# A change to a kernel

A Trainium2 kernel in raw Bass. Each change is traced through the code before it is run; then its result is given, and at the end why.

## The inputs

From the reference program:

~~~python
kernel_name = 'mk_adj_preln_d2_adj_r2_2c888b'
_drawn_inputs = setup_inputs
def setup_inputs(seed: int=0):
    np.random.seed(seed)
    _w = jnp.asarray
    def _rec_inputs():
        import jax
        import jax.numpy as jnp
        _gk = jax.random.key(seed)
        x = -0.001003 + 1 * jax.random.normal(jax.random.fold_in(_gk, 1), (6144, 128), jnp.float32)
        _a = jax.random.bernoulli(jax.random.fold_in(_gk, 2), 0.000325521, (6144, 6144))
        adj = _a.astype(jnp.int32)
        return (x, adj)
    x, adj = _rec_inputs()
    def _L0_gnn_setup():
        import jax, jax.numpy as jnp
        import numpy as np
        M = 6144
        N = 6144
        D = 128
        TEMPERATURE = 0.07
        NEG_PAD = jnp.float32(-2 ** 32 + 1)
        key = jax.random.key(seed)
        k1, k2, k3, k4 = jax.random.split(key, 4)
        xx_anchor = jax.random.normal(k1, (M, D), dtype=jnp.float32)
        inp = jax.random.normal(k2, (N, D), dtype=jnp.float32)
        adj = (jax.random.uniform(k3, (M, N)) < 0.002).astype(jnp.int32)
        limit = jnp.sqrt(6.0 / (D + D)).astype(jnp.float32)
        weight = jax.random.uniform(k4, (D, D), minval=-limit, maxval=limit, dtype=jnp.float32)
        return {'xx_anchor': xx_anchor, 'input': inp, 'adj': adj, 'weight': weight}
    _L0_gnn_all = _L0_gnn_setup()
    _L0_gnn_in = {k: v for k, v in _L0_gnn_all.items() if k in ('input', 'weight')}
    del _L0_gnn_all
    def _L1_gnn_setup():
        import jax, jax.numpy as jnp
        import numpy as np
        N = 4096
        IN = 128
        OUT = 128
        THR = 0.0001
        ALPHA = 0.2
        NEG = -1000000000.0
        key = jax.random.key(seed)
        k1, k2, k3, k4 = jax.random.split(key, 4)
        inp = jax.random.normal(k1, (N, IN), jnp.float32)
        W = jax.random.normal(k2, (IN, OUT), jnp.float32) * (1.414 * np.sqrt(2.0 / (IN + OUT)))
        a = jax.random.normal(k3, (2 * OUT, 1), jnp.float32) * (1.414 * np.sqrt(2.0 / (2 * OUT + 1)))
        adj = jax.random.randint(k4, (N, N), 0, 2, jnp.int32)
        return {'input': inp, 'W': W, 'a': a, 'adj': adj, 'M': N}
    _L1_gnn_all = _L1_gnn_setup()
    _L1_gnn_in = {k: v for k, v in _L1_gnn_all.items() if k in ('W', 'a')}
    del _L1_gnn_all
    return {'x': x, 'adj': adj, 'L0_gnn_input': _L0_gnn_in['input'], 'L0_gnn_weight': _L0_gnn_in['weight'], 'L1_gnn_W': _L1_gnn_in['W'], 'L1_gnn_a': _L1_gnn_in['a']}
def setup_inputs(seed=0):
    import zlib
    import numpy as np
    out = dict(_drawn_inputs(seed))
    spreads = {}
    factors = {}
    for name, (base, spread) in spreads.items():
        noise = np.random.default_rng([zlib.crc32(name.encode()), seed]).standard_normal(out[name].shape)
        drawn = base * np.exp(spread * noise) if base else spread * noise
        out[name] = jnp.asarray(drawn.astype(out[name].dtype))
    for name, factor in factors.items():
        out[name] = (out[name] * factor).astype(out[name].dtype)
    return out
~~~

## The kernel

This version passes the check below. Parts that the changes do not touch are left out, as marked.

~~~python
import concourse.bass as bass
from concourse import mybir
import itertools
from contextlib import ExitStack
F32 = mybir.dt.float32
BF16 = mybir.dt.bfloat16
I32 = mybir.dt.int32
U32 = mybir.dt.uint32
U8 = mybir.dt.uint8
F8 = mybir.dt.float8e4
ALU = mybir.AluOpType
ACT = mybir.ActivationFunctionType
AX = mybir.AxisListType.X
P = 128
# ... lines 15 to 18 left out
THR = 0.0001
# ... lines 20 to 24 left out
        self.eng, self.sem, self.n = eng, sem, 0
# ... lines 26 to 39 left out
    for _ in range(4):
# ... lines 41 to 44 left out
def dense_path(nc, x, adj, inp, w0, w1, a, out):
    N, D = x.shape
    T = N // P
    C = 512
    NC = N // C
    Q = C // P
# ... lines 51 to 54 left out
    with ExitStack() as ctx:
        def sb(name, shape, dt=F32):
            return ctx.enter_context(nc.sbuf_tensor("d_" + name, shape, dt))
        def sem(name):
            return ctx.enter_context(nc.semaphore("d_" + name))
        x_all = sb("x_all", [P, T, D])
# ... lines 61 to 64 left out
        adj_sb = sb("adj", [P, N], I32)
# ... lines 66 to 71 left out
        ident = sb("ident", [P, P])
# ... lines 73 to 82 left out
        src_all = sb("src_all", [P, T])
# ... lines 84 to 88 left out
        top = sb("top", [P, 1])
# ... lines 90 to 103 left out
        with nc.Block() as block:
            @block.sync
            def _(sp):
                sp.dma_start(x_all[:], x_v).then_inc(loaded, 16)
                sp.dma_start(values[:], inp_v).then_inc(loaded, 16)
                sp.dma_start(w_sb[:, 0, :], w0).then_inc(loaded, 16)
                sp.dma_start(w_sb[:, 1, :], w1).then_inc(loaded, 16)
                sp.dma_start(a_sb[:], a_v, allow_slow_non_contiguous=True).then_inc(loaded, 16)
                sp.wait_ge(loaded, 80)
            @block.gpsimd
            def _(pool):
                pool.memset(ident[:], 0.0).then_inc(ident_z, 1)
                pool.memset(ones[:], 1.0).then_inc(ones_r, 1)
                pool.memset(zero_c[:], 0.0)
                pool.wait_ge(ident_z, 1)
                pool.affine_select(out=ident[:], in_=ident[:], compare_op=ALU.not_equal, fill=1.0, base=0,
                                   pattern=[[-1, P]], channel_multiplier=1).then_inc(ident_r, 1)
            @block.vector
            def _(dve):
                dve.wait_ge(loaded, 80)
                dve.wait_ge(ones_r, 1)
                nc.vector.tensor_scalar(a_dst_b[:], ones[:], a_sb[:, 1:2], None, ALU.mult).then_inc(bcast_r, 1)
            @block.scalar
            def _(act):
                act.wait_ge(ident_r, 1)
            @block.tensor
            def _(pe):
                pe.wait_ge(ident_r, 1)
# ... lines 132 to 138 left out
        with nc.Block() as block:
            key_loaded, key_turned, key_kept = sem("key_loaded"), sem("key_turned"), sem("key_kept")
            @block.sync
            def _(sp):
                sp.sem_inc(key_turned, 1)
                with sp.Fori(0, T) as t:
                    sp.wait_ge(key_turned, t + 1)
                    sp.dma_start(key_in[:], inp_v[:, t, :]).then_inc(key_loaded, 16)
            @block.tensor
            def _(pe):
                pe.wait_ge(ident_r, 1)
                pe.sem_inc(key_kept, 1)
                with pe.Fori(0, T) as t:
                    pe.wait_ge(key_loaded, t * 16 + 16)
                    pe.wait_ge(key_kept, t + 1)
                    nc.tensor.transpose(tp_ps[0][:, 0:P], key_in[:], ident[:]).then_inc(key_turned, 1)
            @block.scalar
            def _(act):
                with act.Fori(0, T) as t:
                    act.wait_ge(key_turned, t + 2)
                    nc.scalar.copy(keys_t[:, bass.ds(t * P, P)], tp_ps[0][:, 0:P]).then_inc(key_kept, 1)
        def attention(layer):
# ... lines 161 to 169 left out
            z_r, e_r, row_done = lsem("z_r"), lsem("e_r"), lsem("row_done")
            with nc.Block() as block:
                @block.sync
                def _(sp):
                    sp.sem_inc(adj_used, 1)
                    with sp.Fori(0, T) as t:
                        sp.wait_ge(adj_used, t + 1)
                        sp.dma_start(adj_sb[:], adj[bass.ds(t * P, P), :]).then_inc(adj_loaded, 16)
                @block.gpsimd
                def _(pool):
                    pool.sem_inc(mixed, 1)
                    with pool.Fori(0, T) as t:
                        pool.wait_ge(mixed, t + 1)
                        pool.sem_inc(pool_step, 1)
                        pool.wait_ge(pool_step, 1)
                        pool.memset(scores[:], NEG if layer else NEG_PAD).then_inc(filled, 1)
                        pool.sem_clear(pool_step)
                @block.vector
                def _(dve):
                    link = Chain(dve, chain)
                    with dve.Fori(0, T) as t:
# ... lines 191 to 222 left out
                        nc.vector.tensor_scalar(scores[:], scores[:], row_max[:], None,
                                                ALU.subtract).then_inc(centred, 1)
# ... lines 225 to 238 left out
                        else:
# ... lines 240 to 243 left out
                            dve.wait_ge(e_r, t + 1)
# ... lines 245 to 249 left out
                def _(act):
                    with act.Fori(0, T) as t:
                        if layer == 0:
                            act.wait_ge(hid_turned, t + 1)
                            nc.scalar.copy(hid_t[:], sm_ps[:, 0:P]).then_inc(hid_kept, 1)
                            act.wait_ge(proj_r, t + 1)
                            nc.scalar.copy(proj_t[:], sm_ps[:, P:2 * P]).then_inc(proj_kept, 1)
                        act.wait_ge(centred, t + 1)
                        nc.scalar.activation(scores[:], scores[:], ACT.Exp, bias=zero_c[:],
                                             scale=1.0 if layer else 1.0 / TEMPERATURE,
                                             accum_out=row_sum[:]).then_inc(exp_r, 1)
                        for c in range(NC):
                            act.wait_ge(turned, t * NC + (c + 1))
                            nc.scalar.copy(p_t[:, c % 2, :], tp_ps[c % 2][:]).then_inc(turned_kept, 1)
                        if layer:
                            act.wait_ge(z_r, t + 1)
                            nc.scalar.activation(zneg[:], zneg[:], ACT.Exp, bias=zero_c[:], scale=1.0).then_inc(e_r, 1)
                @block.tensor
                def _(pe):
                    def mix(c):
                        for q in range(Q):
                            k = c * Q + q
                            last = nc.tensor.matmul(out_ps[:, 0:D], p_t[:, c % 2, q * P:(q + 1) * P], values[:, k, :],
                                                    start=(k == 0), stop=(k == T - 1))
                        return last
                    pe.sem_inc(row_done, 1)
                    with pe.Fori(0, T) as t:
                        if layer == 0:
                            pe.wait_ge(hid_r, t + 1)
                            nc.tensor.transpose(sm_ps[:, 0:P], hid[:], ident[:]).then_inc(hid_turned, 1)
                            pe.wait_ge(hid_kept, t + 1)
                            nc.tensor.matmul(sm_ps[:, P:2 * P], w_sb[:, 0, :], hid_t[:],
                                             start=True, stop=True).then_inc(proj_r, 1)
                            pe.wait_ge(proj_kept, t + 1)
                            for c in range(NC):
                                if c >= 2:
                                    pe.wait_ge(score_used, t * NC + (c - 1))
                                nc.tensor.matmul(sc_ps[c % 2][:], proj_t[:], keys_t[:, c * C:(c + 1) * C],
                                                 start=True, stop=True).then_inc(score_r, 1)
                            pe.wait_ge(exp_r, t + 1)
                        else:
                            pe.wait_ge(weights_r, t + 1)
                        pe.wait_ge(row_done, t + 1)
                        for c in range(NC):
                            if c >= 2:
                                pe.wait_ge(turned_kept, t * NC + (c - 1))
                            for q in range(Q):
                                k = c * Q + q
                                last = nc.tensor.transpose(tp_ps[c % 2][:, q * P:(q + 1) * P],
                                                           scores[:, k * P:(k + 1) * P], ident[:])
                            last.then_inc(turned, 1)
                            if c:
                                pe.wait_ge(turned_kept, t * NC + c)
                                mix(c - 1).then_inc(mixed_part, 1)
                        pe.wait_ge(turned_kept, t * NC + NC)
                        mix(NC - 1).then_inc(mixed, 1)
        mixed_part = sem("mixed_part")
        src_now = sb("src_now", [P, 1])
        attention(0)
        hid_r, hid_turned, hid_kept = sem("hid_r"), sem("hid_turned"), sem("hid_kept")
        both_r, both_kept, parts_r, parts_kept = sem("both_r"), sem("both_kept"), sem("parts_r"), sem("parts_kept")
        valid_kept = sem("valid_kept")
        with nc.Block() as block:
            @block.vector
            def _(dve):
                link = Chain(dve, chain)
                with dve.Fori(0, T) as t:
                    layer_norm_relu(link, x_all[:, t, :]).then_inc(hid_r, 1)
                    dve.wait_ge(parts_r, t + 1)
                    link(nc.vector.tensor_scalar(col_valid[:, bass.ds(t * P, P)], out_ps[:, 0:P], 0.0, None,
                                                 ALU.not_equal))
                    dve.sem_inc(valid_kept, 1)
                    link.reset()
            @block.tensor
            def _(pe):
                pe.wait_ge(bcast_r, 1)
                pe.sem_inc(valid_kept, 1)
                with pe.Fori(0, T) as t:
                    pe.wait_ge(hid_r, t + 1)
                    nc.tensor.transpose(tp_ps[0][:, 0:P], hid[:], ident[:]).then_inc(hid_turned, 1)
                    pe.wait_ge(hid_kept, t + 1)
                    nc.tensor.matmul(tp_ps[1][:, 0:P], hid_t[:], w_sb[:, 1, :], start=True, stop=True)
                    nc.tensor.matmul(tp_ps[1][:, P:2 * P], w_sb[:, 1, :], hid_t[:], start=True,
                                     stop=True).then_inc(both_r, 1)
                    pe.wait_ge(both_kept, 2 * t + 2)
                    pe.wait_ge(valid_kept, t + 1)
                    nc.tensor.matmul(sm_ps[:, 0:P], a_dst_b[:], proj_t[:], start=True, stop=True)
                    nc.tensor.matmul(out_ps[:, 0:P], ones[:], proj_t[:], start=True, stop=True)
                    nc.tensor.matmul(sm_ps[:, 2 * P:2 * P + 1], proj_t[:], a_sb[:, 0:1], start=True,
                                     stop=True).then_inc(parts_r, 1)
            @block.scalar
            def _(act):
                with act.Fori(0, T) as t:
                    act.wait_ge(hid_turned, t + 1)
                    nc.scalar.copy(hid_t[:], tp_ps[0][:, 0:P]).then_inc(hid_kept, 1)
                    act.wait_ge(both_r, t + 1)
                    nc.scalar.copy(values[:, t, :], tp_ps[1][:, 0:P]).then_inc(both_kept, 1)
                    nc.scalar.copy(proj_t[:], tp_ps[1][:, P:2 * P]).then_inc(both_kept, 1)
                    act.wait_ge(parts_r, t + 1)
                    nc.scalar.copy(keys_t[:, bass.ds(t * P, P)], sm_ps[:, 0:P]).then_inc(parts_kept, 1)
                    nc.scalar.copy(src_all[:, bass.ds(t, 1)], sm_ps[:, 2 * P:2 * P + 1]).then_inc(parts_kept, 1)
                    act.wait_ge(parts_kept, 2 * t + 2)
        attention(1)
        stored = sem("stored")
        with nc.Block() as block:
            @block.sync
            def _(sp):
                sp.dma_start(out_v, x_all[:]).then_inc(stored, 16)
                sp.wait_ge(stored, 16)
def fast_path(nc, x, adj, inp, w0, w1, a, out, overflow):
    N, D = x.shape
    T = N // P
    B = 4
    SIZES = [B] * (T // B)
    PART = 16
    INP_AT = [8, 12, 16]
    NB = len(SIZES)
    FROM = [sum(SIZES[:b]) for b in range(NB)]
    FOLD = 512
    BLOCKS = N // FOLD
    G = 3
    THIRD = N // G
    TB = THIRD // FOLD
    RING = 5
    SIGNS = 4
# ... lines 375 to 377 left out
    SLOTS = 16
    BG = B * G
    LW = 2 * SLOTS + 1
    LP = LW + 1
    REC = D + 3
# ... lines 383 to 386 left out
    PIECES = 3
    RW = PIECES * SLOTS
    GAP = 512.0
    Q = 8
    NQ = T // Q
    QG = Q * G
    PK = 3 * PIECES + 1
# ... lines 394 to 397 left out
    def rows_of(tensor, b, start=0):
        t0, size = FROM[b] - start, SIZES[b]
        return tensor[t0 * P:(t0 + size) * P, :].rearrange("(p j) d -> p j d", j=size)
# ... lines 401 to 406 left out
    with ctx:
        def sb(name, shape, dt=F32):
            return ctx.enter_context(nc.sbuf_tensor(name, shape, dt))
        def sem(name):
            return ctx.enter_context(nc.semaphore(name))
        def bank(name):
            return ctx.enter_context(nc.psum_tensor(name, [P, 512], F32))
        x_all = sb("x_all", [P, T, D])
        E0 = sb("E0", [P, T, REC])
        arena = sb("arena", [P, RING * THIRD + SIGNS * THIRD // 4 + Q * REC])
# ... lines 417 to 422 left out
        def E(g, first, count):
            if g == 0:
                return E0[:, first:first + count, :]
            at = first * REC if g == 2 else at_E1 + (first - Q) * REC if first >= Q else at_early + first * REC
            return arena[:, at:at + count * REC].rearrange("p (t c) -> p t c", c=REC)
        X_late = arena[:, 0:BG * D].rearrange("p (e d) -> p e d", d=D)
        R_all = sb("R_all", [P, T * G, P], F8)
        RT_all = sb("RT_all", [P, T * G, P], F8)
        ohs_all = sb("ohs_all", [P, T * G, SLOTS], BF16)
        idx_all = sb("idx_all", [P, T * G], U32)
        idx_near = sb("idx_near", [P, T, G], U32)
        src_all = sb("src_all", [P, T])
# ... lines 435 to 439 left out
        lists3 = sb("lists3", [P, 2, B, G, LP], BF16)
# ... lines 441 to 453 left out
        below = sb("below", [P, BG, P], BF16)
# ... lines 455 to 458 left out
        X = sb("X", [P, 2, BG, D])
        no_row = sb("no_row", [P, B, P])
        g_r = sb("g_r", [P, B, D])
        g3 = sb("g3", [P, PIECES, B, D], BF16)
# ... lines 463 to 470 left out
        pick3 = sb("pick3", [P, BG, PIECES, SLOTS], BF16)
        sc = sb("sc", [P, B, SLOTS])
        ex = sb("ex", [P, B, SLOTS])
        mi = sb("mi", [P, B, 2])
        mi_w = sb("mi_w", [P, B, 2])
        mi3 = sb("mi3", [P, B, PIECES, 2], BF16)
        mie = sb("mie", [P, BG, 2])
        d_e = sb("d_e", [P, BG])
        x_e = sb("x_e", [P, BG])
# ... lines 480 to 491 left out
        shift_x = sb("shift_x", [P, T])
        hs = sb("hs", [P, 2, B, REC])
        hs_b = hs[:].rearrange("p q b c -> p (q b c)").bitcast(BF16).rearrange("p (q b c) -> p q b c", q=2, b=B)
        cap = sb("cap", [P, B])
        dst_w = sb("dst_w", [P, B])
# ... lines 497 to 503 stand in the diff
        inp_sum = sb("inp_sum", [P, D])
        tri_lt = sb("tri_lt", [P, P], BF16)
        tri_le = sb("tri_le", [P, P], BF16)
        bits = sb("bits", [P, BLOCKS, P], BF16)
# ... lines 508 to 510 left out
        slot_of = sb("slot_of", [P, BG, SLOTS], BF16)
# ... lines 512 to 515 left out
        w1_t = sb("w1_t", [P, P])
# ... lines 517 to 526 left out
        adj_loaded = [sem(f"adj_loaded{i}") for i in range(RING)]
        x_loaded, w_loaded, inp_loaded = sem("x_loaded"), sem("w_loaded"), sem("inp_loaded")
        key_const, pool_const, pool_chain, chain = sem("key_const"), sem("pool_const"), sem("pool_chain"), sem("chain")
        below_r, R_made, RT_made, lists3_r = sem("below_r"), sem("R_made"), sem("RT_made"), sem("lists3_r")
        act_chain = sem("act_chain")
        wt_r, wt_kept, ws_r, mean_r, init_r = sem("wt_r"), sem("wt_kept"), sem("ws_r"), sem("mean_r"), sem("init_r")
        ws_kept, mean_kept, inp_summed, no_row_r, RT_r = (sem(s) for s in (
            "ws_kept", "mean_kept", "inp_summed", "no_row_r", "RT_r"))
        signed, folded, keys_used = sem("signed"), sem("folded"), sem("keys_used")
        deg_r, pref_r, R_r, lists_r, lists_kept = sem("deg_r"), sem("pref_r"), sem("R_r"), sem("lists_r"), sem("lists_kept")
        idx_r = sem("idx_r")
        X_r = [sem(f"X_r{b}") for b in range(NB)]
        spread_r, spread_used = sem("spread_r"), sem("spread_used")
        so_r, rows_r, centred, ex_r, p_r, pe_r, d_r, exp_e_r, RTp_r = (sem(s) for s in (
            "so_r", "rows_r", "centred", "ex_r", "p_r", "pe_r", "d_r", "exp_e_r", "RTp_r"))
        att_r, ln_r, ln_x_r = sem("att_r"), sem("ln_r"), sem("ln_x_r")
        hid_r, hid_turned, hid_kept, h_r, h_kept, rec_r = (sem(s) for s in (
            "hid_r", "hid_turned", "hid_kept", "h_r", "h_kept", "rec_r"))
        table_stored = [sem("table_stored0"), sem("table_stored1")]
        hx_r, hx_turned, hx_kept, g_made, g_high, g3_r = (sem(s) for s in (
            "hx_r", "hx_turned", "hx_kept", "g_made", "g_high", "g3_r"))
# ... lines 548 to 555 stand in the diff
        def edges(b):
            return bass.ds(FROM[b] * G, SIZES[b] * G)
        def wait(eng, s, value):
            if value > 0:
                eng.wait_ge(s, value)
        def x_of(b):
# ... lines 562 to 564 left out
        p_e = SB[:, 288:288 + BG]
        def shares_of(i):
            return S3[i % 2][:, 256:256 + QG]
# ... lines 568 to 571 left out
        def quads(bank_):
            return bank_[:].rearrange("p (b m) -> p b m", b=B)
        X_flat = X[:].rearrange("p q e d -> p (q e d)")
        def late(start):
            return X_flat[:, start:start + B * D].rearrange("p (b d) -> p b d", d=D)
# ... lines 577 to 591 stand in the diff
        nval, sm2 = code_f[:, 80:80 + Q], code_f[:, 96:96 + Q]
# ... lines 593 to 598 stand in the diff
        def halves(j):
            return [b for b in range(NB) if FROM[b] // B == j]
        def rows4(j):
            return bass.ds(j * B, B)
        def rows8(i):
            return bass.ds(i * Q, Q)
        def edges8(i):
            return bass.ds(i * QG, QG)
        with nc.Block() as block:
            @block.sync
            def _(sp):
                def store(b):
                    sp.wait_ge(rec_r, b + 1)
                    sp.dma_start(table_of(b), hs[:, b % 2, 0:SIZES[b], :]).then_inc(table_stored[b % 2], 16)
                for n in range(NB):
                    for u in range(SIZES[n]):
                        for third in range(G):
                            load = (FROM[n] + u) * G + third
                            wait(sp, signed, load - RING + 1)
                            sp.dma_start(ring[:, load % RING, :],
                                         rows_of(adj, n)[:, u, third * THIRD:(third + 1) * THIRD]
                                         ).then_inc(adj_loaded[load % RING], 16)
                            if load == RING - 1:
                                sp.dma_start(w_sb[:, 0, :], w0).then_inc(w_loaded, 16)
                                sp.dma_start(w_sb[:, 1, :], w1).then_inc(w_loaded, 16)
                                sp.dma_start(a_sb[:, 0:2], a_v, allow_slow_non_contiguous=True).then_inc(w_loaded, 16)
                            if load == 1:
                                full = (NB - 2) * B
                                sp.dma_start(x_all[:, 0:full, :].rearrange("p (b j) d -> p b j d", j=B),
                                             x[0:full * P, :].rearrange("(b p j) d -> p b j d", p=P, j=B)
                                             ).then_inc(x_loaded, 16)
                                for b in (NB - 2, NB - 1):
                                    sp.dma_start(x_all[:, tiles(b), :], rows_of(x, b)).then_inc(x_loaded, 16)
                            if n >= 4 and u * G + third == 9:
                                store(n - 4)
                            if load in INP_AT:
                                part = bass.ds(INP_AT.index(load) * PART, PART)
                                sp.dma_start(inp_sb[:, part, :], inp_v[:, part, :]).then_inc(inp_loaded, 16)
                for b in range(NB - 4, NB):
                    store(b)
                for q in range(2):
                    sp.wait_ge(table_stored[q], 16 * len(range(q, NB, 2)))
                def own(j):
                    for b in halves(j):
                        at = FROM[b] - j * B
# ... lines 644 to 656 stand in the diff
                link = Chain(pool, pool_chain)
                pool.memset(half_c[:], -0.5)
                pool.memset(bits[:], 0.0)
                pool.memset(key_one[:], 0.0)
                link(pool.memset(key_add[:], 0.0))
                for b in range(BLOCKS):
                    last = pool.affine_select(out=bits[:, b, :], in_=bits[:, b, :], compare_op=ALU.not_equal,
# ... lines 664 to 671 left out
                pool.memset(ident[:], 0.0)
# ... lines 673 to 679 left out
                pool.memset(ident_b[:], 0.0)
                link(pool.memset(zero_c[:], 0.0))
                pool.affine_select(out=ident[:], in_=ident[:], compare_op=ALU.not_equal, fill=1.0, base=0,
# ... lines 683 to 701 left out
                def neighbours(b, first, last):
                    pool.wait_ge(idx_r, b + 1)
                    if b < NB - 1:
                        wait(pool, att_r, b - 1)
# ... lines 706 to 711 left out
                def records(g, first, last):
                    for t in range(first, last):
# ... lines 714 to 716 left out
                        ).then_inc(E_r[g][t // Q], 16)
# ... lines 718 to 756 left out
            def _(act):
                link = Chain(act, act_chain)
                act.wait_ge(key_const, 1)
                def convert(n, c):
                    load = FROM[n] * G + c
                    act.wait_ge(adj_loaded[load % RING], (load // RING + 1) * 16)
                    wait(act, folded, load - SIGNS + 1)
                    nc.scalar.activation(sign[:, load % SIGNS, :], ring[:, load % RING, :], ACT.Sign, bias=half_c[:],
                                         scale=1.0, saturate=False).then_inc(signed, 1)
                def hidden_x(b):
                    act.wait_ge(ln_x_r, (FROM[b] + SIZES[b] - 1) // PART + 1)
                    wait(act, hx_turned, b)
# ... lines 769 to 773 left out
                def keep_turned_x(b):
                    act.wait_ge(hx_turned, b + 1)
                    wait(act, g_made, b)
                    nc.scalar.copy(hx_t[:, 0:SIZES[b]], cols(W0, b)).then_inc(hx_kept, 1)
                def keep_high(b):
                    act.wait_ge(g_made, b + 1)
                    wait(act, spread_r, FROM[b])
                    nc.scalar.copy(g3[:, 0, 0:SIZES[b]], cols(W0, b)).then_inc(g_high, 1)
# ... lines 782 to 795 left out
                def keep_h(b):
                    act.wait_ge(h_r, b + 1)
                    wait(act, table_stored[b % 2], 16 * (b // 2))
                    nc.scalar.copy(hs[:, b % 2, 0:SIZES[b], 0:D], cols(W1, b)).then_inc(h_kept, 1)
# ... lines 800 to 807 left out
                def hidden(b):
                    act.wait_ge(ln_r, b + 1)
                    wait(act, hid_turned, b)
# ... lines 811 to 888 left out
            def _(dve):
# ... lines 890 to 895 left out
                tt, ts, stt = nc.vector.tensor_tensor, nc.vector.tensor_scalar, nc.vector.scalar_tensor_tensor
                copy = nc.vector.tensor_copy
# ... lines 898 to 976 left out
                def record(b):
# ... lines 978 to 984 left out
                    pieces = hs_b[:, q, 0:size]
# ... lines 986 to 989 left out
                    tt(pieces[:, :, 2 * D + 2], dst_w[:, 0:size], pieces[:, :, 2 * D + 1], ALU.subtract).then_inc(rec_r, 1)
# ... lines 991 to 1001 left out
                def pieces_of_scores(b):
                    n_e = SIZES[b] * G
                    s, parts = s_e[:, b % 2, 0:n_e], s3[:, 0:n_e]
# ... lines 1005 to 1009 left out
                    tt(pick3[:, 0:n_e], ohs_all[:, edges(b), :].unsqueeze(2).broadcast_to([P, n_e, PIECES, SLOTS]),
                       parts.unsqueeze(3).broadcast_to([P, n_e, PIECES, SLOTS]), ALU.mult).then_inc(so_r, 1)
                def split_g(b):
# ... lines 1013 to 1016 left out
                    tt(g3[:, 2, 0:size], g_r[:, 0:size], g3[:, 1, 0:size], ALU.subtract).then_inc(g3_r, 1)
                def centre(b):
# ... lines 1019 to 1024 left out
                    tt(score_, score_, mi[:, 0:size, 0:1].broadcast_to([P, size, SLOTS]), ALU.subtract).then_inc(centred, 1)
                def normalise(b):
                    size = SIZES[b]
                    parts = mi3[:, 0:size]
# ... lines 1029 to 1034 left out
                    tt(parts[:, :, 2, :], mi_w[:, 0:size], parts[:, :, 1, :], ALU.subtract).then_inc(p_r, 1)
                def differences(b):
# ... lines 1037 to 1041 left out
                    tt(d_e[:, 0:n_e], s_e[:, b % 2, 0:n_e], mie[:, 0:n_e, 0], ALU.subtract).then_inc(d_r, 1)
                def shares(b):
# ... lines 1044 to 1046 left out
                    wait(dve, att_r, b)
# ... lines 1048 to 1055 left out
                def norms_of_x(k):
# ... lines 1057 to 1066 left out
                    stt(shift_x[:, part], mv_x[:, :, 0], -1.0, rstd_x[:, part], ALU.mult, ALU.mult).then_inc(ln_x_r, 1)
                def rows_without_edges(b):
                    wait(dve, att_r, b)
# ... lines 1070 to 1082 left out
                def norms(b):
                    ts(var[:], mv[:, :, 1], EPS, None, ALU.add)
                    link(ts(half_var[:], mv[:, :, 1], EPS, -0.5, ALU.add, ALU.mult))
                    wait(dve, hid_r, b)
                    rsqrt_of(rstd[:], var[:], half_var[:], newton[:])
                    stt(shift[:], mv[:, :, 0], -1.0, rstd[:], ALU.mult, ALU.mult).then_inc(ln_r, 1)
# ... lines 1089 to 1142 left out
                ts(over[:, 0:1], over[:, 0:1], float(FOLD), None, ALU.is_ge)
                ts(over[:, 1:2], over[:, 1:2], float(FOLD), None, ALU.is_ge)
                ts(over[:, 2:3], over[:, 2:3], 0.0, None, ALU.is_gt)
                link(ts(over[:, 3:4], over[:, 3:4], float(P), None, ALU.is_gt))
                nc.vector.reduce_sum(over1[:], over[:], AX).then_inc(over_r, 1)
# ... lines 1148 to 1171 stand in the diff
                    nc.vector.reduce_sum(nval, vm2, AX)
                def norm2(i):
# ... lines 1174 to 1185 stand in the diff
                    dve.wait_ge(shares2_r, i + 1)
                    link(nc.vector.reduce_sum(
                        m3, spread_shares(i)[:, :, 0:3 * PIECES].rearrange("p e (c k) -> p e k c", k=3), AX))
                    m = m3.rearrange("p (t g) k -> p t g k", g=G)
                    for g in range(G):
                        last = tt(u_e[:, :, g], E(g, i * Q, Q)[:, :, D + 2], m[:, :, g, 0], ALU.add)
                    link(last)
                    link(stt(u_e, u_e, ALPHA, u_e, ALU.mult, ALU.max))
                    link(tt(u_e, u_e, m[:, :, :, 1], ALU.subtract))
                    ts(u_e, u_e, 0.0, None, ALU.min).then_inc(d2_r, 1)
                def weights2(i):
                    dve.wait_ge(exp2_e_r, i + 1)
                    link(tt(w_e, x2_e, m3[:, :, 2], ALU.mult))
                    link(stt(w_e, w_e, THR, w_e, ALU.is_ge, ALU.mult))
                    own = QG - BY_ACT
                    tt(shares_of(i)[:, 0:own], w_e[:, 0:own], spread_shares(i)[:, 0:own, PK - 1], ALU.mult)
                    wait(dve, scaled_r, i)
                    link(tt(w_act[:], w_e[:, own:], spread_shares(i)[:, own:, PK - 1], ALU.mult))
                    dve.sem_inc(w_act_r, 1)
                def shares2(j):
                    wait(dve, att2_r, j - 1)
                    w = shares_of(j // 2)[:, (j % 2) * BG:(j % 2 + 1) * BG]
                    n_e = BG if j % 2 == 0 else BG - BY_ACT
                    tt(RTp2[j % 2][:, 0:n_e], RT_all[:, bass.ds(j * BG, n_e), :],
                       w[:, 0:n_e].unsqueeze(2).broadcast_to([P, n_e, P]), ALU.mult).then_inc(RTp2_r, 1)
                def result(j):
                    dve.wait_ge(neg_r, j + 1)
                    link(stt(x_all[:, rows4(j), :], quads(att2[j % 4]), 0.0, x_all[:, rows4(j), :], ALU.max, ALU.add))
# ... lines 1214 to 1219 stand in the diff
                        take(i)
                    if e1:
                        differences2(i - 1)
                    if e2:
                        result(2 * (i - 2))
                    if e1:
                        weights2(i - 1)
                        shares2(2 * (i - 1))
                    if i < NQ:
                        centre2(i)
                    if e1:
# ... lines 1231 to 1236 stand in the diff
                link.reset()
            @block.tensor
            def _(pe):
                mm, tr = nc.tensor.matmul, nc.tensor.transpose
                pe.wait_ge(key_const, 1)
                def fold(n, c):
                    tile, third = FROM[n] + c // G, c % G
                    load = tile * G + third
                    if third == 0:
                        wait(pe, keys_used, tile - 1)
                    pe.wait_ge(signed, load + 1)
                    bank_ = K[tile % 2]
                    if third == 0:
                        mm(bank_[:], key_one[:], key_add[:], start=True, stop=False)
                    for j in range(TB):
                        last = mm(bank_[:], bits[:, third * TB + j, :], sign[:, load % SIGNS, j * FOLD:(j + 1) * FOLD],
                                  start=False, stop=(third == G - 1 and j == TB - 1))
                    last.then_inc(folded, 1)
                def spread(b, t):
# ... lines 1256 to 1258 left out
                    wait(pe, spread_used, FROM[b] + t // 3)
                    for g in range(G):
                        for c in range(PIECES):
# ... lines 1262 to 1264 left out
                def first_edges(b):
                    pe.wait_ge(deg_r, b + 1)
                    wait(pe, lists_kept, b)
                    wait(pe, rec_r, b - 2)
# ... lines 1269 to 1271 left out
                    mm(SA[:, BG:BG + n_e], tri_le[:], rhs, start=True, stop=True).then_inc(pref_r, 1)
                def make_R(b):
                    pe.wait_ge(below_r, b + 1)
                    wait(pe, spread_used, FROM[b])
                    for i in range(0, SIZES[b] * G, 4):
# ... lines 1277 to 1279 left out
                        mm(one_hot_bank(i // 4)[:, 0:width * P], step_of[:],
                           below[:, i:i + width].rearrange("p e r -> p (e r)"), start=True, stop=True).then_inc(R_made, 1)
# ... lines 1282 to 1320 left out
                def attend(b):
                    pe.wait_ge(no_row_r, b + 1)
                    pe.wait_ge(RTp_r, b + 1)
                    if att_of(b) is W1:
                        wait(pe, h_kept, b)
# ... lines 1326 to 1332 left out
                def turn_hx(b):
                    pe.wait_ge(hx_r, b + 1)
                    wait(pe, g3_r, b)
                    wait(pe, spread_used, FROM[b])
# ... lines 1337 to 1344 left out
                def turn_hid(b):
                    pe.wait_ge(hid_r, b + 1)
                    wait(pe, h_kept, b)
# ... lines 1348 to 1350 left out
                def project_hid(b):
                    pe.wait_ge(hid_kept, b + 1)
                    pe.wait_ge(lists_kept, min(b + 3, NB))
                    wait(pe, rec_r, b)
# ... lines 1355 to 1358 left out
                for n in range(NB + 5):
# ... lines 1360 to 1399 left out
                    if n == 0:
                        pe.wait_ge(pool_const, 1)
                        pe.wait_ge(w_loaded, 48)
                        tr(W0[:, 0:P], w_sb[:, 1, :], ident[:]).then_inc(wt_r, 1)
                        pe.wait_ge(wt_kept, 1)
                        mm(W0[:, P:P + 3], w1_t[:], a_sb[:], start=True, stop=True).then_inc(ws_r, 1)
                        pe.wait_ge(ws_kept, 1)
                    if n == 1:
                        pe.wait_ge(inp_summed, 1)
                        mm(W1[:, 0:D], ones[:], inp_sum[:], start=True, stop=True).then_inc(mean_r, 1)
# ... lines 1410 to 1457 stand in the diff
        overflowed = nc.values_load(overflow[0:1, 0:1], min_val=0, max_val=4 * P)
        with nc.If(overflowed > LIMIT):
            dense_path(nc, *args)
        nc.end_ifs()
INPUTS = ["x", "adj", "L0_gnn_input", "L0_gnn_weight", "L1_gnn_W", "L1_gnn_a"]
def kernel(**inputs):
    import numpy as np
    import concourse.bacc as bacc
    from concourse.bass_utils import run_bass_kernel_spmd
    nc = bacc.Bacc("TRN2", target_bir_lowering=False, num_devices=1)
    arrays, args = {}, []
    for name in INPUTS:
        array = np.ascontiguousarray(inputs[name])
        arrays["in_" + name] = array
        args.append(nc.dram_tensor("in_" + name, array.shape, mybir.dt.from_np(array.dtype), kind="ExternalInput").ap())
    out = nc.dram_tensor("out_x", arrays["in_x"].shape, F32, kind="ExternalOutput").ap()
    build(nc, *args, out)
    result = run_bass_kernel_spmd(nc, [arrays], core_ids=[0])
    return result.results[0]["out_x"]
~~~

## The check

Each version is built for the chip and then run in the instruction-level simulator with its race detector on. The run must end, and the outputs must be finite and agree with the reference within bounds. A version can fail by a data race, a semaphore race, a deadlock, NaN or inf, wrong values, a read of memory that it has not written, or a refusal by the build. The simulator fills memory that was never written with NaN and refuses most reads of bytes that still belong to an earlier tile.

## Change 1, to the kernel above

~~~diff
--- before.py
+++ after.py
@@ -497,7 +497,6 @@
         ident = sb("ident", [P, P])
         step_of = sb("step_of", [P, P], BF16)
         ident_b = sb("ident_b", [P, P], BF16)
-        src3 = sb("src3", [P, T, PIECES], BF16)
         src_w = sb("src_w", [P, T])
         w_act = sb("w_act", [P, BY_ACT])
         ones = sb("ones", [P, P])
@@ -548,8 +547,8 @@
         over_r, over_sum = sem("over_r"), sem("over_sum")
         E_r = [[sem(f"E{g}_r{i}") for i in range(NQ)] for g in range(G)]
         h2_r = [sem("h2_r0"), sem("h2_r1")]
-        take_r, rows2_r, cen2, ex2_r, pk_r, shares2_r, d2_r, exp2_e_r, RTp2_r, att2_r, src_r, neg_r, w_act_r, scaled_r, e_r, out_r, out_stored = (
-            sem(s) for s in ("take_r", "rows2_r", "cen2", "ex2_r", "pk_r", "shares2_r", "d2_r", "exp2_e_r", "RTp2_r",
+        take_early_r, take_r, rows2_r, cen2, ex2_r, pk_r, shares2_r, d2_r, exp2_e_r, RTp2_r, att2_r, src_r, neg_r, w_act_r, scaled_r, e_r, out_r, out_stored = (
+            sem(s) for s in ("take_early_r", "take_r", "rows2_r", "cen2", "ex2_r", "pk_r", "shares2_r", "d2_r", "exp2_e_r", "RTp2_r",
                              "att2_r", "src_r", "neg_r", "w_act_r", "scaled_r", "e_r", "out_r", "out_stored"))
         def tiles(b):
             return bass.ds(FROM[b], SIZES[b])
@@ -577,15 +576,19 @@
         RTp2 = [RTp[:], X_flat[:, 0:BG * P].rearrange("p (e r) -> p e r", r=P)]
         zr = [late(BG * P), hid[:]]
         h2 = [hs[:, q, :, 0:D] for q in range(2)]
-        sel = [b[:, 0:QG * RW].rearrange("p (t g c s) -> p t g c s", t=Q, g=G, c=PIECES) for b in (
-            g3[:].rearrange("p c b d -> p (c b d)"), below[:].rearrange("p e r -> p (e r)"))]
+        SEL = QG * RW
+        spare = BG * P + B * D
+        sel_at = [g3[:].rearrange("p c b d -> p (c b d)"), below[:].rearrange("p e r -> p (e r)"),
+                  bits[:].rearrange("p b r -> p (b r)"), X_flat[:, spare:spare + SEL // 2].bitcast(BF16),
+                  arena[:, T * REC:T * REC + SEL // 2].bitcast(BF16)]
+        sel = [sel_at[i % len(sel_at)][:, 0:SEL].rearrange("p (t g c s) -> p t g c s", t=Q, g=G, c=PIECES)
+               for i in range(NQ)]
         cand_w = cand[:].rearrange("p b l e -> p (b l e)")
         above_w = above[:].rearrange("p g b s -> p (g b s)")
         sm = code_f[:, 112:112 + B]
         sc2, vm2, ex2 = (cand_w[:, i * Q * SLOTS:(i + 1) * Q * SLOTS].rearrange("p (t s) -> p t s", s=SLOTS)
                          for i in range(3))
         pk, pk_w = (above_w[:, i * Q * 3:(i + 1) * Q * 3].rearrange("p (t k) -> p t k", k=3) for i in range(2))
-        pk3 = above_w[:, 48:48 + Q * PK // 2].bitcast(BF16).rearrange("p (t k) -> p t k", k=PK)
         u_e = above_w[:, 96:96 + QG].rearrange("p (t g) -> p t g", g=G)
         x2_e, w_e = above_w[:, 120:120 + QG], above_w[:, 144:144 + QG]
         m3 = code_f[:, 0:3 * QG].rearrange("p (e k) -> p e k", k=3)
@@ -593,6 +596,8 @@
         RPARTS = [sum((SIZES[k] * G + 3) // 4 for k in range(b)) for b in range(NB + 1)]
         def parts_of(b):
             return RPARTS[b + 1] - RPARTS[b]
+        pk3 = lists3[:].rearrange("p q b g l -> p (q b g l)")[:, 0:T * PK].rearrange("p (t k) -> p t k", k=PK)
+        pk_parts = pk3[:, :, 0:3 * PIECES].rearrange("p t (c k) -> p t c k", k=3)
         S2 = [W0, W1]
         S3 = [SA, SB]
         att2 = [K[0], K[1], G0, G1]
@@ -644,13 +649,14 @@
                         sp.dma_start(hs[:, j % 2, at:at + SIZES[b], :], table_of(b)).then_inc(h2_r[j % 2], 16)
                 own(0)
                 own(1)
-                for j in range(T // B):
+                for j in range(T // B + 1):
                     if j + 2 < T // B:
                         sp.wait_ge(att2_r, j + 1)
                         own(j + 2)
-                    sp.wait_ge(out_r, j + 1)
-                    for b in halves(j):
-                        sp.dma_start(rows_of(out, b), x_all[:, tiles(b), :]).then_inc(out_stored, 16)
+                    if j >= 1:
+                        sp.wait_ge(out_r, j)
+                        for b in halves(j - 1):
+                            sp.dma_start(rows_of(out, b), x_all[:, tiles(b), :]).then_inc(out_stored, 16)
                 sp.wait_ge(out_stored, 16 * NB)
             @block.gpsimd
             def _(pool):
@@ -1148,24 +1154,28 @@
                 dve.wait_ge(over_sum, 1)
                 copy(overflow[0:1, 0:1], SB[0:1, 511:512])
                 def pieces_of_own():
-                    link(copy(src3[:, :, 0], src_all[:]))
-                    link(tt(src_w[:], src_all[:], src3[:, :, 0], ALU.subtract))
-                    link(copy(src3[:, :, 1], src_w[:]))
-                    tt(src3[:, :, 2], src_w[:], src3[:, :, 1], ALU.subtract).then_inc(src_r, 1)
+                    link(copy(pk_parts[:, :, 0, 0], src_all[:]))
+                    link(tt(src_w[:], src_all[:], pk_parts[:, :, 0, 0], ALU.subtract))
+                    link(copy(pk_parts[:, :, 1, 0], src_w[:]))
+                    tt(pk_parts[:, :, 2, 0], src_w[:], pk_parts[:, :, 1, 0], ALU.subtract).then_inc(src_r, 1)
+                def take_third(i, g):
+                    dve.wait_ge(E_r[g][i], Q * 16)
+                    pieces = E(g, i * Q, Q)[:, :, D:D + 2].bitcast(BF16)[:, :, 0:PIECES]
+                    return tt(sel[i][:, :, g], ohs_all[:, edges8(i), :].rearrange("p (t g) s -> p t g s", g=G)[:, :, g, :]
+                              .unsqueeze(2).broadcast_to([P, Q, PIECES, SLOTS]),
+                              pieces.unsqueeze(3).broadcast_to([P, Q, PIECES, SLOTS]), ALU.mult)
+                def take_early(i):
+                    if i >= len(sel_at):
+                        dve.wait_ge(rows2_r, i - len(sel_at) + 1)
+                    for g in range(G - 1):
+                        last = take_third(i, g)
+                    last.then_inc(take_early_r, 1)
                 def take(i):
-                    for g in range(G):
-                        dve.wait_ge(E_r[g][i], Q * 16)
-                        pieces = E(g, i * Q, Q)[:, :, D:D + 2].bitcast(BF16)[:, :, 0:PIECES]
-                        last = tt(sel[i % 2][:, :, g], ohs_all[:, edges8(i), :].rearrange("p (t g) s -> p t g s", g=G)[:, :, g, :]
-                                  .unsqueeze(2).broadcast_to([P, Q, PIECES, SLOTS]),
-                                  pieces.unsqueeze(3).broadcast_to([P, Q, PIECES, SLOTS]), ALU.mult)
-                    last.then_inc(take_r, 1)
-                    dve.wait_ge(take_r, i + 1)
+                    take_third(i, G - 1).then_inc(take_r, 1)
                 def centre2(i):
                     dve.wait_ge(rows2_r, i + 1)
                     link(nc.vector.reduce_sum(sc2, S2[i % 2][:, 0:Q * RW].rearrange("p (t c s) -> p t s c", t=Q, c=PIECES), AX))
                     link(stt(sc2, sc2, ALPHA, sc2, ALU.mult, ALU.max))
-                    copy(pk[:, :, 0], src_all[:, rows8(i)])
                     ts(vm2, sc2, -0.1 * FAR, None, ALU.is_gt)
                     link(nc.vector.reduce_max(pk[:, :, 1], sc2, AX))
                     tt(sc2, sc2, pk[:, :, 1:2].broadcast_to([P, Q, SLOTS]), ALU.subtract).then_inc(cen2, 1)
@@ -1174,12 +1184,13 @@
                     dve.wait_ge(ex2_r, i + 1)
                     link(nc.vector.reduce_sum(sm2, ex2, AX))
                     link(nc.vector.reciprocal(pk[:, :, 2], sm2))
-                    pieces = pk3[:, :, 0:3 * PIECES].rearrange("p t (c k) -> p t c k", k=3)
-                    stt(pk3[:, :, PK - 1], pk[:, :, 2], THR, nval, ALU.is_gt, ALU.mult)
-                    link(copy(pieces[:, :, 0, :], pk))
-                    link(tt(pk_w, pk, pieces[:, :, 0, :], ALU.subtract))
-                    link(copy(pieces[:, :, 1, :], pk_w))
-                    tt(pieces[:, :, 2, :], pk_w, pieces[:, :, 1, :], ALU.subtract).then_inc(pk_r, 1)
+                    pieces = pk_parts[:, rows8(i), :, 1:3]
+                    both, rest = pk[:, :, 1:3], pk_w[:, :, 1:3]
+                    stt(pk3[:, rows8(i), PK - 1], pk[:, :, 2], THR, nval, ALU.is_gt, ALU.mult)
+                    link(copy(pieces[:, :, 0, :], both))
+                    link(tt(rest, both, pieces[:, :, 0, :], ALU.subtract))
+                    link(copy(pieces[:, :, 1, :], rest))
+                    tt(pieces[:, :, 2, :], rest, pieces[:, :, 1, :], ALU.subtract).then_inc(pk_r, 1)
                 def spread_shares(i):
                     return S3[i % 2][:, 0:QG * PK].rearrange("p (e k) -> p e k", k=PK)
                 def differences2(i):
@@ -1214,6 +1225,8 @@
                     dve.wait_ge(e_r, j + 1)
                     stt(x_all[:, rows4(j), :], zr[j % 2], -1.0, x_all[:, rows4(j), :], ALU.add, ALU.add).then_inc(out_r, 1)
                 pieces_of_own()
+                for i in range(len(sel_at)):
+                    take_early(i)
                 for i in range(NQ + 2):
                     e1, e2 = 0 <= i - 1 < NQ, 0 <= i - 2
                     if i < NQ:
@@ -1231,6 +1244,8 @@
                         shares2(2 * (i - 1) + 1)
                     if i < NQ:
                         norm2(i)
+                    if i + len(sel_at) < NQ:
+                        take_early(i + len(sel_at))
                     if e2:
                         result(2 * (i - 2) + 1)
                 link.step()
@@ -1410,48 +1425,65 @@
                 pe.wait_ge(over_r, 1)
                 mm(SB[0:1, 511:512], over1[:], ones[:, 0:1], start=True, stop=True).then_inc(over_sum, 1)
                 def rows2(i):
+                    pe.wait_ge(take_r, i + 1)
+                    for t in range(Q):
+                        last = score_of_third(i, t, G - 1)
+                    last.then_inc(rows2_r, 1)
+                def score_of_third(i, t, g):
+                    return mm(S2[i % 2][:, t * RW:(t + 1) * RW], RT_all[:, (i * Q + t) * G + g, :],
+                              sel[i][:, t, g].rearrange("p c s -> p (c s)"), start=False,
+                              stop=(t == Q - 1 and g == G - 1))
+                def rows2_early(i):
                     pe.wait_ge(src_r, 1)
                     wait(pe, cen2, i - 1)
                     parts = S2[i % 2][:, 0:Q * RW].rearrange("p (t c s) -> p t c s", t=Q, c=PIECES)
-                    mm(parts, ident_b[:], src3[:, rows8(i), :].unsqueeze(3).broadcast_to([P, Q, PIECES, SLOTS]),
+                    mm(parts, ident_b[:], pk_parts[:, rows8(i), :, 0].unsqueeze(3).broadcast_to([P, Q, PIECES, SLOTS]),
                        start=True, stop=False)
                     mm(parts[:, :, 0, :], ident_b[:], pen_all[:, rows8(i), :], start=False, stop=False)
-                    pe.wait_ge(take_r, i + 1)
+                    pe.wait_ge(take_early_r, i + 1)
                     for t in range(Q):
-                        for g in range(G):
-                            last = mm(S2[i % 2][:, t * RW:(t + 1) * RW], RT_all[:, (i * Q + t) * G + g, :],
-                                      sel[i % 2][:, t, g].rearrange("p c s -> p (c s)"), start=False,
-                                      stop=(t == Q - 1 and g == G - 1))
-                    last.then_inc(rows2_r, 1)
+                        for g in range(G - 1):
+                            score_of_third(i, t, g)
                 def edge_shares2(i):
                     pe.wait_ge(pk_r, i + 1)
                     for t in range(Q):
                         for g in range(G):
                             e = t * G + g
-                            last = mm(S3[i % 2][:, e * PK:(e + 1) * PK], R_all[:, i * QG + e, :], pk3[:, t, :],
+                            last = mm(S3[i % 2][:, e * PK:(e + 1) * PK], R_all[:, i * QG + e, :], pk3[:, i * Q + t, :],
                                       start=True, stop=True)
                     last.then_inc(shares2_r, 1)
+                def own_rows2(j):
+                    wait(pe, out_r, j - 3)
+                    pe.wait_ge(h2_r[j % 2], 16 * sum(len(halves(k)) for k in range(j % 2, j + 1, 2)))
+                    mm(quads(att2[j % 4]), ident[:], h2[j % 2], start=True, stop=False)
                 def attend2(j):
                     pe.wait_ge(RTp2_r, j + 1)
                     if j % 2 == 1:
                         pe.wait_ge(scaled_r, j // 2 + 1)
-                    wait(pe, out_r, j - 3)
-                    pe.wait_ge(h2_r[j % 2], 16 * sum(len(halves(k)) for k in range(j % 2, j + 1, 2)))
                     for t in range(B):
-                        mm(att2[j % 4][:, t * D:(t + 1) * D], ident[:], h2[j % 2][:, t, :], start=True, stop=False)
                         for g in range(G):
                             last = mm(att2[j % 4][:, t * D:(t + 1) * D], RTp2[j % 2][:, t * G + g, :],
-                                      E(g, j * B + t, 1)[:, 0, 0:D], start=False, stop=(g == G - 1))
+                                      E(g, j * B + t, 1)[:, 0, 0:D], start=False, stop=(t == B - 1 and g == G - 1))
                     last.then_inc(att2_r, 1)
                 for i in range(NQ + 2):
+                    if i == 0:
+                        rows2_early(i)
+                    if 0 <= i - 1 < NQ:
+                        own_rows2(2 * (i - 1))
                     if i < NQ:
                         rows2(i)
+                    if i == NQ:
+                        own_rows2(2 * (i - 1) + 1)
                     if 0 <= i - 1 < NQ:
                         attend2(2 * (i - 1))
                     if i < NQ:
                         edge_shares2(i)
+                    if 0 <= i - 1 < NQ - 1:
+                        own_rows2(2 * (i - 1) + 1)
                     if 0 <= i - 1 < NQ:
                         attend2(2 * (i - 1) + 1)
+                    if i + 1 < NQ:
+                        rows2_early(i + 1)
 def build(nc, *args):
     with nc.sbuf_tensor("overflow", [P, 1], I32) as overflow:
         fast_path(nc, *args, overflow)
~~~

### Trace

1. Diff, in order.
- `src3` is dropped.
- Semaphore `take_early_r` is new.
- `sel` grows from two buffers (`g3`, `below`) to five, adding `bits`, `X_flat[spare:]` and `arena[T*REC:]`.
- The old `pk3` in `above_w` goes. A new `pk3` lies over `lists3`, all T tiles, with view `pk_parts`.
- The sync store loop lags one trip behind the reload loop.
- `pieces_of_own` writes `pk_parts[..., 0]`.
- `take` splits into `take_early` (g=0,1) and `take` (g=2), and the self-wait on `take_r` goes.
- `centre2` loses its copy to `pk[:, :, 0]`; `norm2` writes k=1,2 only.
- The DVE loop gains early takes.
- PE: `rows2` splits in two, `own_rows2` leaves `attend2`, and the order changes.

2. Sizes. Constants: T=48, B=4, Q=8, NQ=6, G=3, QG=24, RW=48, REC=131, BG=12, PK=10. SEL=1152 bf16. `g3` holds 1536, `below` 1536 and `bits` 12*128=1536. `X_flat` has 3072 floats; spare=1536+512=2048, so slot 3 is 2048..2624, clear of `RTp2[1]` (0..1536) and `zr[0]` (1536..2048). `lists3` has 2*4*3*34=816 bf16 against 480 needed. Everything fits.

3. Does slot 4 hit gathered records? It takes arena floats 6288..6864 of 13336. E(2) covers 0..6288 and ends where slot 4 starts. E(1) tiles 8..47 need 5240 floats from `at_E1`, which stands in left-out lines. If they end at 12288, where ring and sign space end, they start at 7048, leaving 760 free floats above 6288, enough for 576. If `at_E1` were T*REC they would collide. The printed lines show no overlap, so the point stays a residual risk.

4. Who still reads the reused buffers? `bits` is read by `fold` on PE, `lists3` by the list matmuls, and X by score and attention work. `pieces_of_own` and `take_early` follow all first-phase DVE work (records, norms), which depends on every att/h result. The folded keys are consumed far earlier. The ring bytes under slot 4 were last read by `convert`, upstream of `fold`. Those reads lie upstream of the last `record`, as far as the printed waits show.

5. Are all bytes of `pk3` written before PE reads them? Column k=0 of the three pieces comes from `pieces_of_own` for all 48 tiles, signalled by `src_r`. Columns k=1,2 and column 9 come from `norm2(i)`, signalled by `pk_r`. 3*3+1=10, so `pk3[:, i*Q+t, :]` is fully written. `rows2_early(i+1)` reads only k=0 of rows i+1. `norm2(i+1)` writes other bytes and later, after `ex2_r`. No race. `pk[:, :, 0]` is no longer written and no longer read: `both` and `rest` are 1:3.

6. Operand `pk_parts[:, rows8(i), :, 0].unsqueeze(3).broadcast_to(...)` has free dims 8 (step 10), 3 (step 3), 16 (step 0): three free dims plus partition, which fits the 4-D form in the Trainium skill's SBUF page. `h2[j%2]` is [P,4,128], 512 moving columns into one bank; legal.

7. `sel` recycling. Trips 0..4 use distinct slots. `take_early(5)` runs at the end of DVE trip 0 and waits `rows2_r >= 1`; `rows2(0)` has then read all of slot 0, both early and late parts, because PE matmuls complete in order. `take(5)` at trip 5 writes g=2 of the same slot, after that wait. Closed.

8. The removed `dve.wait_ge(take_r, i+1)`: did anything rest on it? Of the following DVE work, `differences2` reads `spread_shares`, `u_e` and `E` column D+2 and does not write `sel`; a slot's rewrite waits for `rows2_r` (step 7). `centre2` waits `rows2_r`, which is downstream of `take_r`. PE needs both semaphores: `take_early_r >= i+1` and `take_r >= i+1`, each incremented only by DVE in order. No consumer is left bare.

9. PE deadlock, trip 0. `rows2_early(0)` needs `src_r` 1 and `take_early_r` 1. DVE runs early 0..4 first, needing only E_r[0], E_r[1] gathers; no ring reuse exists among E tiles. The Pool lines for the issue order are left out, but the E areas printed have one place per tile, so no release from layer 2 is required. Then come `rows2(0)`, `centre2(0)`, `norm2(0)`, `edge_shares2(0)`; `rows2_early(1)` waits nothing on `cen2`.

10. Middle trip i=3. `own_rows2(4)` needs `out_r` 1 and h2_r[0] 48. Sync trip j=2 issues `own(4)` after `att2_r` 3, having passed `out_r` 1 at j=1. `result(0)` ran in DVE trip 2 and `attend2(2)` in PE trip 2. `rows2(3)` then frees `centre2(3)`. At the end, `own_rows2(5)` needs `out_r` 2 (`result(1)`, DVE trip 2) and `own(5)` after `att2_r` 4 (PE trip 2). Both are met. `rows2_early(4)` needs `cen2` 3, from DVE trip 2.

11. Last trips. i=5: `own_rows2(8)` needs `out_r` 5 (`result(4)`, DVE trip 4); sync j=6 needs `att2_r` 7 and has passed `out_r` 5. i=6: `own_rows2(10)` needs `out_r` 7 (`result(6)`, trip 5), and `own(10)` needs `att2_r` 9. `own_rows2(11)` now precedes `attend2(10)`: it needs `out_r` 8 (`result(7)`, end of trip 5), and sync j=9 needs `att2_r` 10, which is `attend2(9)` in PE trip 5. Met. It runs once, since `i - 1 < NQ - 1` excludes trip 6. Sync j=12 waits `out_r` 12 and stores tile group 11. All 12 stores are issued.

12. Is h2 overwritten too soon? `own(j+2)` waits `att2_r` j+1; `own_rows2(j)` precedes `attend2(j)` on PE, so the read is finished. At most one load per h2 semaphore is in flight and waits use full counts.

13. PSUM groups. `own_rows2` uses `start=True` over the full bank `att2[j%4]`, then start=False matmuls add. PE work between goes to other banks (W, and in the last trip the other G bank). The Trainium skill's PSUM page says that a `first_mm` in the same bank, or a PE transpose of 1- or 2-byte elements there, clears the bits; neither comes between, so the sums hold. The `S2` group opened in `rows2_early` likewise survives `own_rows2`. Reuse of `S2[i%2]` is behind `cen2 >= i-1`, and `centre2` links its PSUM read before `cen2`. Reuse of `att2` is behind `out_r >= j-3`, after the readers of group j-4. For j<4, PE has already passed `take_r` 1, behind all first-layer DVE reads.

14. Weighing. No printed fault is found. The riskiest new access is slot 4 of `sel` in the arena, whose clearance rests on `at_E1`; the E(2) bound of 48*131=6288 closes one side, and a gap of 760 floats can exist on the other. The riskiest ordering, slot 0's rewrite, is closed by `dve.wait_ge(rows2_r, i - len(sel_at) + 1)`. The forecast is that the version passes.

Verdict before the run: it passes the check (chance of passing: 77 in 100).

### Result

The version passed the check. It also gave the right result on a Trainium2 chip.

## Why change 1 passed

A near version was refused by the build:

~~~text
AssertionError: ran out of SBUF while allocating tensor w1_t (dt.float32[128, 128]); need 512B, have 352B (base=228992, top=229344)
  line 1511, in kernel: build(nc, *args, out)
  line 1489, in build: stored = fast_path(nc, *args, overflow, out_stored)
  line 516, in fast_path: w1_t = sb("w1_t", [P, P])
  line 409, in sb: return ctx.enter_context(nc.sbuf_tensor(name, shape, dt))
~~~

From that version to this one (the hunks that bear on the fault; 5 others are left out):

~~~diff
--- before.py
+++ after.py
@@ -498,5 +498,4 @@
         step_of = sb("step_of", [P, P], BF16)
         ident_b = sb("ident_b", [P, P], BF16)
-        pk3 = sb("pk3", [P, T, PK], BF16)
         src_w = sb("src_w", [P, T])
         w_act = sb("w_act", [P, BY_ACT])
@@ -598,4 +597,5 @@
         def parts_of(b):
             return RPARTS[b + 1] - RPARTS[b]
+        pk3 = lists3[:].rearrange("p q b g l -> p (q b g l)")[:, 0:T * PK].rearrange("p (t k) -> p t k", k=PK)
         pk_parts = pk3[:, :, 0:3 * PIECES].rearrange("p t (c k) -> p t c k", k=3)
         S2 = [W0, W1]
~~~

The tightest place is SBUF space. The change gives `pk3` room for the pieces of all T tiles at once: 48 * 10 bf16, or 960 bytes per partition.

The line that keeps it right is `pk3 = lists3[:].rearrange("p q b g l -> p (q b g l)")[:, 0:T * PK]...`. It takes those 480 elements from the 816 that `lists3` already owns, so nothing new is allocated. Dropping `src3` also returns 48 * 3 * 2 = 288 bytes.

The near version had `pk3 = sb("pk3", [P, T, PK], BF16)` instead. Its message says `w1_t` needs 512B with 352B left (base=228992, top=229344), which is 160 bytes short. Without the 960 bytes the base at `w1_t` is 228032, leaving 1312 bytes before it and 800 after. That is why the allocation passes there. The rule, that the total must stay below the printed top, comes from the message.

Sharing the bytes is safe only because the first layer's use of `lists3` is over before `pieces_of_own()` writes. Some of the lines that order this are left out, and the passing run with the race detector supports it. The `out_r` wait and the stores that now lag one trip, and the changed `stop` flag, take no SBUF.

The trace in hindsight. The forecast was right. Step 2 decided the part that matters here: 816 elements in `lists3` against 480 needed. It checked that the views fit their hosts and that slot 3 is clear of `RTp2[1]` and `zr[0]`. No step set out the SBUF saving: 960 bytes not allocated for `pk3`, and 288 returned from `src3`. Steps 3 and 4 rested on left-out lines (`at_E1`, and the last first-layer readers of the reused buffers), and step 9 on the left-out Pool lines. The pass settles these doubts for this build in the simulator: no overlap or race was reported. The chip run gave the right result. Steps 7, 10 and 11 recount correctly: slot 0 is rewritten after `rows2_r` 1, and the `out_r` and `att2_r` values are all reached in time.

To carry over. When a change widens a per-group buffer to cover all tiles in a kernel whose SBUF is nearly full, count its bytes and check whether it is a new allocation or a view. For a view, check the host's size, that the host's earlier use, reads and writes, is over, and that no other view in use at the same time overlaps it.
